# A change to a kernel

A Trainium2 kernel in raw Bass. Each change is traced through the code before it is run; then its result is given, and at the end why.

## The inputs

From the reference program:

~~~python
kernel_name = 'mk_prb_d1_jaxref_r4_58ec1c'
~~~

The reference program's inputs, by name, type and shape:

~~~text
L0_attn_inputs_q: float32 [16, 512, 256]
L0_attn_Wq: float32 [256, 256]
L0_attn_bq: float32 [256]
L0_attn_Wk: float32 [256, 256]
L0_attn_bk: float32 [256]
L0_attn_Wv: float32 [256, 256]
L0_attn_bv: float32 [256]
L0_attn_Wo: float32 [256, 256]
L0_attn_bo: float32 [256]
L0_ffn_w_in: float32 [1024, 256]
L0_ffn_w_out: float32 [256, 512]
L0_ffn_w1: float32 [1024, 256]
L0_ffn_w2: float32 [8, 256, 512]
L0_ffn_wg: float32 [2, 256]
L0_ffn_we: float32 [8, 256]
L0_ffn_gb: float32 [2]
L0_ffn_eb: float32 [8]
~~~

## The kernel

This version passes the check below. Parts that the changes do not touch are left out, as marked.

~~~python
import numpy as np
import concourse.bass as bass
from concourse import mybir
from contextlib import ExitStack
def layer_program(nc, x, w_k, w_v, w_q, w_o, w_in, w_out, w_exp, w_rt, b_q, b_v, b_k, b_o, b_rt,
                  c_ident, c_tri, c_head, c_heads, c_spread, c_row, c_part, out):
    f32, f32r, bf16, i32 = mybir.dt.float32, mybir.dt.float32r, mybir.dt.bfloat16, mybir.dt.int32
    ALU = mybir.AluOpType
    ACT = mybir.ActivationFunctionType
    AX = mybir.AxisListType.X
    P = 128
    B, S, D = 16, 512, 256
    N = B * S
    TB = S // P
    DC = D // P
    HC = 4
    E = 8
    NCLS = 12
    NSLOT = 32
    TILES = (N + NCLS * (P - 1)) // P
    NG = (TILES + TB - 1) // TB
    NT = NG * TB
    LAST_TILES = TILES - (NG - 1) * TB
    SENT = NCLS * N
    ROWS = SENT + P
    UNIT = (2 * 1024 + E * HC * D) // B
    EPS_LN, EPS_N = 1e-5, 1e-6
    xn_d = nc.dram_tensor("xn_d", (N + P, D), f32, kind="Internal").ap()
    base_d = nc.dram_tensor("base_d", (N + P, D), f32, kind="Internal").ap()
    tab_d = nc.dram_tensor("tab_d", (ROWS, 4), i32, kind="Internal").ap()
    ctx = ExitStack()
    with ctx:
        def sb(name, shape, dt):
            return ctx.enter_context(nc.sbuf_tensor(name, shape, dt))
        def sem(name):
            return ctx.enter_context(nc.semaphore(name))
        def pair(name, shape):
            return sb(name + "_hi", shape, f32r), sb(name + "_lo", shape, f32r)
        KL = D + 10
        wkv_hi, wkv_lo = pair("wkv", [P, DC, KL + D])
        wq_hi, wq_lo = pair("wq", [P, DC, D])
        win_hi, win_lo = pair("win", [P, DC, 1024])
        wout_hi, wout_lo = pair("wout", [P, HC, D])
        wexp_hi, wexp_lo = pair("wexp", [P, B * UNIT])
        wo = sb("wo", [P, DC, D], f32)
        wstage = sb("wstage", [P, UNIT], f32)
        xt = sb("xt", [P, TB, D], f32)
        res = sb("res", [P, TB, D], f32)
        xn = sb("xn", [P, TB, D], f32)
        xnT_hi, xnT_lo = pair("xnT", [P, DC, S])
        kb = sb("kb", [P, TB, D], f32)
        expt = sb("expt", [P, 2, 512], f32)
        relut = sb("relut", [P, 2, 512], f32)
        phik = sb("phik", [P, TB, D], f32)
# ... lines 55 to 58 left out
        gated = sb("gated", [P, 2, S], f32)
        h_hi, h_lo = pair("h", [P, HC, S])
        m_hi, m_lo = pair("m", [P, DC, D])
        rsplit = qn_hi[0:32, 1, :]
        ident = sb("ident", [P, P], f32)
        triones = sb("triones", [P, 2, P], bf16)
        tri_f = relut[:, 0, 0:P]
        wrt_f = relut[:, 1, 384:384 + 10 * DC].rearrange("p (c n) -> p c n", c=DC)
        head = sb("head", [P, P], f32)
        heads = sb("heads", [P, DC, 16], f32)
        spread = sb("spread", [32, DC, P], f32r)
        spread_f = relut[0:32, 0, P:3 * P].rearrange("p (c n) -> p c n", c=DC)
        NROW = 16 + 4 * NSLOT
        crow = sb("crow", [P, NROW], f32)
        cpart = sb("cpart", [P, 6], f32)
        bq = sb("bq", [P, DC], f32)
        nbq = sb("nbq", [P, DC], f32)
        bv = sb("bv", [P, DC, P], f32)
        bk = sb("bk", [P, D], f32)
        bo = sb("bo", [P, D], f32)
        brt = sb("brt", [P, 10], f32)
        stats = sb("stats", [P, TB, 6], f32)
        mv = sb("mv", [P, TB, 2], f32)
        var = sb("var", [P, TB], f32)
        mhalf = sb("mhalf", [P, TB], f32)
# ... lines 84 to 86 left out
        kvm = relut[:, 0, 0:DC * P].rearrange("p (c n) -> p c n", c=DC)
        kvT = relut[:, 1, 0:DC * P].rearrange("p (c n) -> p c n", c=DC)
        rn = sb("rn", [P, TB, 32], f32)
        lg = sb("lg", [P, TB, 10], f32)
# ... lines 91 to 104 left out
        pos_i = sb("pos_i", [P, TB], i32)
        tok = sb("tok", [P, TB], f32)
        rows = sb("rows", [P, TB, 4], i32)
        fill = relut[:, 1, 0:4 * N // P].bitcast(i32).rearrange("p (n w) -> p n w", w=4)
        cnt_i = sb("cnt_i", [P, NSLOT], i32)
        memb = sb("memb", [P, NSLOT], f32)
        memt = relut[:, 1, 256:256 + 3 * NSLOT].rearrange("p (n c) -> p n c", n=3)
# ... lines 112 to 124 left out
        part = cpart[:, 1:2]
        tok0 = cpart[:, 2:6]
        bank = [ctx.enter_context(nc.psum_tensor(f"bank{i}", [P, 512], f32)) for i in range(8)]
        setup_ld = sem("setup_ld")
        x_ld = sem("x_ld")
        w_ld = sem("w_ld")
        xn_st = sem("xn_st")
        base_st = sem("base_st")
        fill_st = sem("fill_st")
        w_split = sem("w_split")
        w_round = sem("w_round")
        fill_set = sem("fill_set")
        const_set = sem("const_set")
        passed = sem("passed")
        v_link = sem("v_link")
        g_link = sem("g_link")
        wexp_split = sem("wexp_split")
# ... lines 142 to 153 left out
        thi = sem("thi")
        v_rdy = sem("v_rdy")
        ek_rdy = sem("ek_rdy")
# ... lines 157 to 166 left out
        kb_rdy = sem("kb_rdy")
        phik_rdy = sem("phik_rdy")
# ... lines 169 to 188 left out
        res_rdy = sem("res_rdy")
# ... lines 190 to 209 left out
        def wait(e, s, n):
            if not isinstance(n, int) or n > 0:
                e.wait_ge(s, n)
        def wait_apart(e, s, n):
            wait(e, s, n)
            if not isinstance(n, int):
                e.sem_inc(passed, 1)
        def rounds(e, body, n):
            body(0, False)
            with e.Fori(1, n - 1) as i:
                body(i, False)
            body(n - 1, True)
        def flat(buf):
            return buf[:, :, :].rearrange("p t n -> p (t n)")
        def by_chunk(cols, n):
            return cols.rearrange("p (c n) -> p c n", n=n)
        stage = [
            (by_chunk(flat(kb)[:, 0:DC * D], D), w_k, wkv_hi[:, :, 0:D], wkv_lo[:, :, 0:D]),
            (wrt_f, w_rt, wkv_hi[:, :, D:KL], wkv_lo[:, :, D:KL]),
            (by_chunk(flat(kb)[:, DC * D:2 * DC * D], D), w_v, wkv_hi[:, :, KL:KL + D], wkv_lo[:, :, KL:KL + D]),
            (by_chunk(expt[:, 0, :], D), w_q, wq_hi[:, :, :], wq_lo[:, :, :]),
            (flat(phik), w_in[:, 0, :], win_hi[:, 0, :], win_lo[:, 0, :]),
            (flat(phiq), w_in[:, 1, :], win_hi[:, 1, :], win_lo[:, 1, :]),
            (by_chunk(flat(gated), D), w_out, wout_hi[:, :, :], wout_lo[:, :, :]),
        ]
        def x_rows(b):
            return x[bass.ds(b, 1), :, :].rearrange("o (t p) d -> p (o t) d", p=P)
        def rows_of(d, b):
            return d[bass.ds(b * S, S), :].rearrange("(t p) d -> p t d", p=P)
        zero_rows = wexp_lo[:, 0:D].bitcast(f32)
        def mm3(e, to, w_hi, w_lo, m_hi_, m_lo_, first_, last_, free=False):
            e.matmul(to, w_hi, m_hi_, start=first_, stop=False, skip_group_check=free)
            e.matmul(to, w_hi, m_lo_, start=False, stop=False, skip_group_check=free)
            return e.matmul(to, w_lo, m_hi_, start=False, stop=last_, skip_group_check=free)
        @block.sync
        def _(sp):
            sp.dma_start(xt[:, :, :], x[0, :, :].rearrange("(t p) d -> p t d", p=P)).then_inc(x_ld, 16)
            for to, of in ((ident[:], c_ident), (tri_f, c_tri), (head[:], c_head), (heads[:], c_heads), (spread_f, c_spread),
                           (crow[:], c_row), (cpart[:], c_part), (bq[:], b_q), (bv[:, :, :].rearrange("p c n -> p (c n)"), b_v), (bk[:], b_k), (bo[:], b_o), (brt[:], b_rt),
                           (wo[:], w_o)):
                sp.dma_start(to, of).then_inc(setup_ld, 16)
            for buf, of, _, _ in stage:
                sp.dma_start(buf, of).then_inc(setup_ld, 16)
            sp.wait_ge(fill_set, 3)
            for c in range(NCLS):
                sp.dma_start(tab_d[c * N:(c + 1) * N, :].rearrange("(p n) w -> p n w", p=P), fill[:, :, :]).then_inc(fill_st, 16)
            sp.dma_start(tab_d[SENT:ROWS, :], fill[:, 0, :]).then_inc(fill_st, 16)
            sp.dma_start(xn_d[N:N + P, :], zero_rows).then_inc(fill_st, 16)
            sp.dma_start(base_d[N:N + P, :], zero_rows).then_inc(fill_st, 16)
            def tables(g, opening):
                wait_apart(sp, tab_ld, 16 * TB * g)
                if opening:
                    sp.wait_ge(infoi_rdy, 1)
                    sp.wait_ge(fill_st, 16 * (NCLS + 3))
                at = [sp.value_load(info_i[0:1, 2, bass.ds(g * TB + t, 1)], min_val=0, max_val=SENT) for t in range(TB)]
                if opening:
                    sp.wait_ge(row_st, 16 * TB * B)
                for t in range(TB):
                    sp.dma_start(tab[:, bass.ds(g * TB + t, 1), :].rearrange("p t w -> p (t w)"),
                                 tab_d[bass.ds(at[t], P), :]).then_inc(tab_ld, 16)
            def load_store(b, last):
                wait(sp, wexp_split, b)
                sp.dma_start(wstage[:, :], w_exp[:, bass.ds(b * UNIT, UNIT)]).then_inc(w_ld, 16)
                if not last:
                    sp.wait_ge(res_rdy, b + 1)
                    sp.wait_ge(xn_rdy, b + 1)
                    sp.dma_start(xt[:, :, :], x_rows(b + 1)).then_inc(x_ld, 16)
                    sp.wait_ge(xn_rdy, b + 2)
                    sp.dma_start(rows_of(xn_d, b + 1), xn[:, :, :]).then_inc(xn_st, 16)
                else:
                    tables(0, True)
                sp.wait_ge(base_rdy, DC * (b + 1))
                sp.dma_start(rows_of(base_d, b), res[:, :, :]).then_inc(base_st, 16)
            sp.wait_ge(xn_rdy, 1)
            sp.dma_start(rows_of(xn_d, 0), xn[:, :, :]).then_inc(xn_st, 16)
            rounds(sp, load_store, B)
            with sp.Fori(1, NG) as g:
                tables(g, False)
            sp.wait_ge(xn_st, 16 * B)
            sp.wait_ge(base_st, 16 * B)
        @block.tensor
        def _(pe):
            def transposes(banks, done, free_sem, free_of, ready, ready_n):
                pe.wait_ge(ready, ready_n)
                for c in range(DC):
                    wait(pe, free_sem[c], free_of[c])
                    for t in range(TB):
                        mm = pe.transpose(bank[banks[c]][:, t * P:(t + 1) * P], xn[:, t, c * P:(c + 1) * P], ident[:, :])
                    mm.then_inc(done, 1)
            def normaliser(k):
                t, c = k // DC, k % DC
                return pe.matmul(bank[6][:, 16 * t:16 * t + 16], phiq[:, c, t * P:(t + 1) * P], khead[:, c, :],
                                 start=(c == 0), stop=(c == DC - 1))
            def hidden(j, banks, frees, w_hi, w_lo, done, beside=None, n=S):
                for half in range(2):
                    if half == 0:
                        wait(pe, frees[0][0], frees[0][1])
                    else:
                        wait(pe, frees[1][0], frees[1][1])
                    lo = half * 512 + j * P
                    for c in range(DC):
                        mm = mm3(pe, bank[banks[half]][:, 0:n], w_hi[:, c, lo:lo + P], w_lo[:, c, lo:lo + P],
                                 xnT_hi[:, c, 0:n], xnT_lo[:, c, 0:n], c == 0, c == DC - 1)
                        if beside is not None:
                            for k in range(2):
                                small = beside(4 * half + 2 * c + k)
                if beside is not None:
                    small.then_inc(nb_done, 1)
                mm.then_inc(done, 1)
            def batch(b, last):
                for t in range(TB):
# ... lines 321 to 336 left out
                                 wkv_hi[:, c, KL:KL + D], wkv_lo[:, c, KL:KL + D], t % 2 == 0 and c == 0, c == DC - 1, True)
                    if t % 2 == 1:
                        mm.then_inc(v_done, 1)
                for o in range(DC):
                    if o == 0:
                        wait(pe, mlo_rdy, b)
                    else:
                        wait(pe, base_rdy, DC * b - 1)
                    for c in range(DC):
                        mm = mm3(pe, bank[4 + o][:, :], wq_hi[:, c, o * P:(o + 1) * P], wq_lo[:, c, o * P:(o + 1) * P],
                                 xnT_hi[:, c, :], xnT_lo[:, c, :], c == 0, c == DC - 1)
                    mm.then_inc(q_done, 1)
                hidden(0, (6, 7), ((base_rdy, DC * b), (v_rdy, 2 * b + 1)), win_hi, win_lo, hid_done)
                pe.wait_ge(phik_rdy, 2 * (b + 1))
                pe.wait_ge(v_rdy, 2 * (b + 1))
                for c in range(DC):
# ... lines 353 to 361 left out
                pe.wait_ge(kvm_rdy, b + 1)
                pe.wait_ge(eq_rdy, DC * (b + 1))
                for c in range(DC):
                    mm = pe.transpose(bank[5][:, c * P:(c + 1) * P], kvm[:, c, :], ident[:, :])
                mm.then_inc(kvt_done, 1)
                pe.wait_ge(oh_rdy, b + 1)
                W = NSLOT
# ... lines 369 to 375 left out
                hidden(3, (0, 1), ((sil_rdy, HC * b + 2), (gate_rdy, HC * b + 2)), win_hi, win_lo, hid_done)
                pe.wait_ge(rn_rdy, b + 1)
                for t in range(TB):
                    mm = pe.transpose(bank[7][0:32, t * P:(t + 1) * P], rn[:, t, :], ident[:, :])
                mm.then_inc(nb_done, 1)
                pe.wait_ge(kvT_rdy, b + 1)
                pe.wait_ge(gate_rdy, HC * b + 3)
                for c in range(DC):
                    mm = pe.matmul(bank[4][:, c * D:(c + 1) * D], kvT[:, c, :], wo[:, c, :], start=True, stop=True)
# ... lines 385 to 414 left out
                for t in range(TB):
                    mm = mm3(pe, y(t), h_hi[:, 3, t * P:(t + 1) * P], h_lo[:, 3, t * P:(t + 1) * P],
                             wout_hi[:, 3, :], wout_lo[:, 3, :], False, True, True)
                    if t % 2 == 1:
                        mm.then_inc(y_done, 1)
            pe.wait_ge(const_set, 3)
            pe.wait_ge(setup_ld, 16 * (13 + len(stage)))
            transposes((2, 3), t_done, (t_done, t_done), (0, 0), xn_rdy, 1)
            pe.wait_ge(w_split, 1)
            rounds(pe, batch, B)
            w1_hi = wexp_hi[:, 0:2048].rearrange("p (c n) -> p c n", c=DC)
# ... lines 426 to 465 left out
            rounds(pe, group, NG)
        @block.scalar
        def _(act):
            act.wait_ge(setup_ld, 16 * (13 + len(stage)))
            for buf, _, hi, _ in stage:
                act.copy(hi, buf).then_inc(w_round, 1)
            def t_high(b):
                for c in range(DC):
                    act.wait_ge(t_done, DC * b + c + 1)
                    wait(act, hid_done, HC * b)
                    act.copy(xnT_hi[:, c, :], bank[2 + c][:, :]).then_inc(thi, 1)
# ... lines 477 to 480 left out
            def high(j, n, gate, hhi, cols=S):
                act.wait_ge(gate, n + 1)
                act.copy(h_hi[:, j, 0:cols], gated[:, j % 2, 0:cols]).then_inc(hhi, 1)
            def batch(b, last):
                for i in range(2):
                    act.wait_ge(v_done, 2 * b + i + 1)
                    wait(act, acc_done, b)
                    act.copy(v[:, 2 * i:2 * i + 2, :, 0:P],
                             bank[7 if i == 0 else 0][:, :].rearrange("p (t c n) -> p t c n", t=2, c=DC)).then_inc(v_rdy, 1)
                    act.wait_ge(kb_rdy, TB * b + 2 * i + 2)
                    wait(act, phiq_rdy, DC * (b - 1) + i + 1)
                    src = kb[:, 2 * i:2 * i + 2, :].rearrange("p t n -> p (t n)")
                    act.activation(expt[:, i, :], src, ACT.Relu, scale=-1.0).then_inc(neg_rdy, 1)
                    act.wait_ge(neg_rdy, 4 * b + i + 1)
                    act.activation(expt[:, i, :], expt[:, i, :], ACT.Exp, scale=-1.0).then_inc(ek_rdy, 1)
                for o in range(DC):
                    act.wait_ge(q_done, DC * b + o + 1)
                    act.wait_ge(phik_rdy, 2 * b + o + 1)
                    act.activation(expt[:, o, :], bank[4 + o][:, :], ACT.Relu, bias=nbq[:, o:o + 1], scale=-1.0).then_inc(neg_rdy, 1)
                    act.activation(relut[:, o, :], bank[4 + o][:, :], ACT.Relu, bias=bq[:, o:o + 1])
                    act.wait_ge(neg_rdy, 4 * b + o + 3)
                    act.activation(expt[:, o, :], expt[:, o, :], ACT.Exp, scale=-1.0).then_inc(eq_rdy, 1)
                act.wait_ge(lg_rdy, b + 1)
                act.activation(ex[:, :, :], lg[:, :, :], ACT.Exp).then_inc(ex_rdy, 1)
                wait(act, y_done, DC * b)
                gates = (6, 0, 3, 0)
                for j in range(HC):
                    silu(j, HC * b + j, hid_done, gates[j], hlo_rdy, sil_rdy)
                    if j == 3:
                        act.wait_ge(nb_done, 4 * b + 2)
                        act.copy(rsplit, bank[7][0:32, :]).then_inc(rhi_rdy, 1)
                        act.wait_ge(m_done, b + 1)
                        act.copy(m_hi[:, :, :].rearrange("p c n -> p (c n)"), bank[4][:, :]).then_inc(mhi_rdy, 1)
                    if j == 2:
                        act.wait_ge(kvt_done, b + 1)
                        act.wait_ge(rt_done, b + 1)
                        act.copy(kvT[:, :, :].rearrange("p c n -> p (c n)"), bank[5][:, 0:DC * P]).then_inc(kvT_rdy, 1)
                    high(j, HC * b + j, gate_rdy, hhi_rdy)
                for c in range(DC):
                    act.wait_ge(qn_rdy, DC * b + c + 1)
                    act.copy(qn_hi[:, c, :], qn[:, c, :]).then_inc(qhi_rdy, 1)
                if not last:
                    t_high(b + 1)
            t_high(0)
            act.wait_ge(fill_st, 16 * (NCLS + 3))
            rounds(act, batch, B)
            def st_high(g):
                for c in range(DC):
                    act.wait_ge(st_done, DC * g + c + 1)
                    wait(act, shid_done, HC * g)
                    act.copy(xnT_hi[:, c, :], bank[1 + c][:, :]).then_inc(sthi, 1)
# ... lines 532 to 546 left out
        def _(dve):
            LN_LINKS, RT_LINKS, RK_LINKS = 2, 25, 3
            PER = LN_LINKS + RT_LINKS + RK_LINKS
            state = [0, 0]
            def start(n):
                state[:] = n, 0
# ... lines 553 to 556 left out
            def norm(b):
                dve.wait_ge(x_ld, 16 * (b + 1))
                for t in range(TB):
                    ins = dve.bn_stats(stats[:, t, :], xt[:, t, :])
                link(ins)
                if not isinstance(b, int):
                    dve.sem_inc(passed, 1)
                for t in range(TB):
                    ins = dve.bn_aggr(mv[:, t, :], stats[:, t, :])
                link(ins)
                dve.tensor_scalar(var[:, :], mv[:, :, 1], EPS_LN, None, ALU.add).then_inc(var_rdy, 1)
            def normalise(b):
                dve.wait_ge(rstd_rdy, b + 1)
                wait(dve, xn_st, 16 * b)
                wait(dve, t_done, DC * b)
                for t in range(TB):
                    ins = dve.tensor_scalar(xn[:, t, :], xt[:, t, :], mv[:, t, 0:1], rstd[:, t:t + 1], ALU.subtract, ALU.mult)
                ins.then_inc(xn_rdy, 1)
            def t_low(b):
                for c in range(DC):
                    dve.wait_ge(thi, DC * b + c + 1)
                    dve.tensor_tensor(xnT_lo[:, c, :], bank[2 + c][:, :], xnT_hi[:, c, :].bitcast(f32), ALU.subtract).then_inc(tlo, 1)
# ... lines 579 to 587 left out
            def probabilities(b):
                dve.wait_ge(ex_rdy, b + 1)
                link(dve.tensor_tensor(gg[:, :, 1], ex[:, :, 1], ex[:, :, 0], ALU.is_gt))
                link(dve.tensor_scalar(gg[:, :, 0], gg[:, :, 1], -1.0, 1.0, ALU.mult, ALU.add))
                link(dve.tensor_tensor(gsum[:, :], ex[:, :, 0], ex[:, :, 1], ALU.add))
                g4 = gg[:, :, :].unsqueeze(3).broadcast_to([P, TB, 2, 4])
                link(dve.tensor_tensor(exs[:, :, :, :], ex[:, :, 2:10].rearrange("p t (g e) -> p t g e", g=2), g4, ALU.mult))
                link(dve.tensor_tensor(w4[:, :, :], exs[:, :, 0, :], exs[:, :, 1, :], ALU.add))
                link(dve.tensor_reduce(esum[:, :], w4[:, :, :], AX, ALU.add))
                link(dve.tensor_tensor(esum[:, :], esum[:, :], gsum[:, :], ALU.mult))
                link(dve.reciprocal(gsum[:, :], esum[:, :]))
                link(dve.tensor_tensor(w4[:, :, :], w4[:, :, :], gsum[:, :].unsqueeze(2).broadcast_to([P, TB, 4]), ALU.mult))
            def best_two(b):
                msk = pair_mask.rearrange("p (j i) -> p j i", j=4).unsqueeze(1).broadcast_to([P, TB, 4, 4])
                link(dve.tensor_tensor(cmp[:, :, :, :], wj, wi, ALU.is_gt))
                link(dve.tensor_tensor(cmq[:, :, :, :], wj, wi, ALU.is_equal))
                link(dve.tensor_tensor(cmq[:, :, :, :], cmq[:, :, :, :], msk, ALU.mult))
                link(dve.tensor_tensor(cmp[:, :, :, :], cmp[:, :, :, :], cmq[:, :, :, :], ALU.add))
                link(dve.tensor_reduce(win[:, :, :], cmp[:, :, :, :], AX, ALU.add))
                link(dve.tensor_scalar(win[:, :, :], win[:, :, :], 2.0, None, ALU.is_ge))
                link(dve.tensor_tensor(cmp[:, :, :, :], win[:, :, :].unsqueeze(3).broadcast_to([P, TB, 4, 4]),
                                       win[:, :, :].unsqueeze(2).broadcast_to([P, TB, 4, 4]), ALU.mult))
                link(dve.tensor_tensor(cmp[:, :, :, :], cmp[:, :, :, :], msk, ALU.mult))
                pr = cmp[:, :, :, :].rearrange("p t j i -> p t (j i)")
                for g in range(2):
                    ins = dve.tensor_tensor(oh[:, :, 16 * g:16 * g + 16], pr, gg[:, :, g:g + 1].broadcast_to([P, TB, 16]), ALU.mult)
                ins.then_inc(oh_rdy, 1)
# ... lines 615 to 639 left out
            def batch(b, last):
                start(LN_LINKS + PER * b)
                def k_in(t):
                    dve.wait_ge(k_done, TB * b + t + 1)
                    dve.tensor_tensor(kb[:, t, :], bank[t][:, 0:D], bk[:, :], ALU.add)
                    dve.tensor_tensor(lg[:, t, :], bank[t][:, D:KL], brt[:, :], ALU.add).then_inc(kb_rdy, 1)
                def phi_k(i):
                    dve.wait_ge(ek_rdy, 2 * b + i + 1)
                    wait(dve, acc_done, b)
                    dve.scalar_tensor_tensor(phik[:, 2 * i:2 * i + 2, :].rearrange("p t n -> p (t n)"),
                                             kb[:, 2 * i:2 * i + 2, :].rearrange("p t n -> p (t n)"), 0.0,
                                             expt[:, i, :], ALU.max, ALU.add).then_inc(phik_rdy, 1)
                for t in range(TB):
                    k_in(t)
                phi_k(0)
                logits_in(b)
                phi_k(1)
                for o in range(DC):
                    dve.wait_ge(eq_rdy, DC * b + o + 1)
                    wait(dve, nb_done, 4 * (b - 1) + 1)
                    dve.tensor_tensor(phiq[:, o, :], expt[:, o, :], relut[:, o, :], ALU.add).then_inc(phiq_rdy, 1)
                probabilities(b)
                acc = bank[2][:, 0:DC * (P + 1)].rearrange("p (c n) -> p c n", c=DC)
                dve.wait_ge(acc_done, b + 1)
                dve.tensor_copy(ksum[:, :], acc[:, :, P]).then_inc(kstep, 1)
                dve.wait_ge(kstep, 6 * b + 1)
                for c in range(DC):
# ... lines 667 to 669 left out
                for c in range(DC):
                    ins = dve.scalar_tensor_tensor(kvm[:, c, :], bv[:, c, :], ksum[:, c:c + 1], acc[:, c, 0:P],
                                                   ALU.mult, ALU.add)
                ins.then_inc(kstep, 1)
                dve.wait_ge(kstep, 6 * b + 3)
                dve.tensor_tensor(kvm[:, :, :], kvm[:, :, :], head[:, :].unsqueeze(1).broadcast_to([P, DC, P]),
                                  ALU.mult).then_inc(kvm_rdy, 1)
                wait(dve, rt_done, b)
                best_two(b)
# ... lines 679 to 719 left out
            def tile_list():
                dve.wait_ge(v_link, LN_LINKS + PER * (B - 1) + RT_LINKS + RK_LINKS)
                steps = [0]
                def step(ins):
                    ins.then_inc(t_link, 1)
                    steps[0] += 1
                    dve.wait_ge(t_link, steps[0])
# ... lines 727 to 741 left out
                step(dve.scalar_tensor_tensor(memt[:, 2, :], memt[:, 2, :], part128, memb[:, :], ALU.add, ALU.mult))
                step(dve.tensor_reduce(info[:, 0:3], memt, AX, ALU.add))
                dve.tensor_scalar(info[:, 2:3], info[:, 2:3], float(SENT), None, ALU.add).then_inc(info_rdy, 1)
            dve.wait_ge(setup_ld, 16 * (13 + len(stage)))
            dve.tensor_scalar(nbq[:, :], bq[:, :], -1.0, None, ALU.mult)
            dve.memset(triones[:, 1, :], 1.0)
            dve.memset(v[:, :, :, P:P + 1], 1.0)
            dve.tensor_copy(triones[:, 0, :], tri_f)
            dve.tensor_copy(spread[:, :, :], spread_f)
            dve.tensor_copy(run[:, :], slot_row)
            dve.tensor_copy(tok[:, :], tok0).then_inc(const_set, 1)
            dve.wait_ge(const_set, 3)
            start(0)
            norm(0)
            normalise(0)
            for n, (buf, _, hi, lo) in enumerate(stage):
                dve.wait_ge(w_round, n + 1)
                ins = dve.tensor_tensor(lo, buf, hi.bitcast(f32), ALU.subtract)
                if n == 3:
                    dve.wait_ge(thi, DC)
                    t_low(0)
            ins.then_inc(w_split, 1)
            rounds(dve, batch, B)
            def st_low(g):
                for c in range(DC):
                    dve.wait_ge(sthi, DC * g + c + 1)
                    dve.tensor_tensor(xnT_lo[:, c, :], bank[1 + c][:, :], xnT_hi[:, c, :].bitcast(f32), ALU.subtract).then_inc(stlo, 1)
# ... lines 769 to 792 left out
        def _(pool):
            pool.memset(fill[:, :, 1:4], 0).then_inc(fill_set, 1)
            pool.memset(fill[:, :, 0:1], N).then_inc(fill_set, 1)
            pool.memset(wexp_lo[:, 0:D].bitcast(f32), 0.0).then_inc(fill_set, 1)
            pool.memset(mhalf[:, :], -0.5).then_inc(const_set, 1)
            pool.memset(rows[:, :, 3:4], 0).then_inc(const_set, 1)
            pool.wait_ge(const_set, 3)
            def reciprocal_root(b):
                pool.wait_ge(var_rdy, b + 1)
                pool.tensor_tensor(rstd[:, :], var[:, :], mhalf[:, :], ALU.pow).then_inc(rstd_rdy, 1)
            def low(j, n, hhi, hlo):
                pool.wait_ge(hhi, n + 1)
                pool.tensor_tensor(h_lo[:, j, :], gated[:, j % 2, :], h_hi[:, j, :].bitcast(f32), ALU.subtract).then_inc(hlo, 1)
            def batch(b, last):
                wait(pool, base_st, 16 * b)
                pool.wait_ge(x_ld, 16 * (b + 1))
                pool.wait_ge(setup_ld, 16 * (13 + len(stage)))
                pool.tensor_tensor(res[:, :, :], xt[:, :, :], bo[:, :].unsqueeze(1).broadcast_to([P, TB, D]), ALU.add).then_inc(res_rdy, 1)
                wait_apart(pool, w_ld, 16 * (b + 1))
                pool.tensor_copy(wexp_hi[:, bass.ds(b * UNIT, UNIT)], wstage[:, :]).then_inc(g_link, 1)
                pool.wait_ge(g_link, b + 1)
                pool.tensor_tensor(wexp_lo[:, bass.ds(b * UNIT, UNIT)], wstage[:, :],
                                   wexp_hi[:, bass.ds(b * UNIT, UNIT)].bitcast(f32), ALU.subtract).then_inc(wexp_split, 1)
                low(0, HC * b, hhi_rdy, hlo_rdy)
                low(1, HC * b + 1, hhi_rdy, hlo_rdy)
                if not last:
                    reciprocal_root(b + 1)
                low(2, HC * b + 2, hhi_rdy, hlo_rdy)
                def table_out():
                    wait_apart(pool, row_rdy, b + 1)
                    for t in range(TB):
                        pool.indirect_dma_start(tab_d, bass.IndirectOffsetOnAxis(ap=pos_i[:, t:t + 1], axis=0),
                                                rows[:, t, :], None).then_inc(row_st, 16)
                if last:
                    table_out()
                low(3, HC * b + 3, hhi_rdy, hlo_rdy)
                if not last:
                    table_out()
            reciprocal_root(0)
            pool.wait_ge(fill_st, 16 * (NCLS + 3))
            rounds(pool, batch, B)
            def gather(d, to, idx, done):
                for t in range(TB):
                    pool.indirect_dma_start(to[:, t, :], None, d, bass.IndirectOffsetOnAxis(ap=idx[:, t:t + 1], axis=0)).then_inc(done, 16)
# ... lines 837 to 868 left out
def constants():
    P, D, N = 128, 256, 8192
    p = np.arange(P)
    ident = np.eye(P, dtype=np.float32)
    tri = (p[:, None] < p[None, :]).astype(np.float32)
    head = (p[:, None] // 16 == p[None, :] // 16).astype(np.float32)
    f = (np.arange(2)[None, :, None] * P + p[:, None, None]) // 16
    heads = (f == np.arange(16)[None, None, :]).astype(np.float32)
    spread = np.ascontiguousarray(np.concatenate([heads, heads], 2).transpose(2, 1, 0))
    pairs = [(g, j, i) for g in range(2) for j in range(4) for i in range(4) if j < i]
    mask = np.zeros((4, 4), np.float32)
    row, ea, eb = (np.zeros(32, np.float32) for _ in range(3))
    for n, (g, j, i) in enumerate(pairs):
        mask[j, i] = 1
        slot = 16 * g + 4 * j + i
        row[slot], ea[slot], eb[slot] = n * N, (4 * g + j) * 4 * D, (4 * g + i) * 4 * D
    crow = np.concatenate([mask.ravel(), row, ea, eb, row - 12 * N])
    crow = np.ascontiguousarray(np.broadcast_to(crow, (P, crow.size)))
    part = np.stack([p * P, p] + [t * P + p for t in range(4)], 1).astype(np.float32)
    return {"c_ident": ident, "c_tri": tri, "c_head": head, "c_heads": heads, "c_spread": spread,
            "c_row": crow, "c_part": part}
def kernel(**inputs):
    import concourse.bacc as bacc
    from concourse.bass_utils import run_bass_kernel_spmd
    a = {k: np.asarray(v) for k, v in inputs.items()}
    def chunks(w):
        k, n = w.shape
        return np.ascontiguousarray(w.reshape(k // 128, 128, n).transpose(1, 0, 2))
    def every(b):
        return np.ascontiguousarray(np.broadcast_to(b, (128, b.size)))
    w1 = chunks(a["L0_ffn_w1"].T).reshape(128, -1)
    w2 = np.ascontiguousarray(a["L0_ffn_w2"].transpose(0, 2, 1).reshape(8, 4, 128, 256).transpose(2, 0, 1, 3)).reshape(128, -1)
    arrays = {
        "x": a["L0_attn_inputs_q"],
        "w_k": chunks(a["L0_attn_Wk"]),
        "w_v": chunks(a["L0_attn_Wv"]),
        "w_q": chunks(a["L0_attn_Wq"]),
        "w_o": chunks(a["L0_attn_Wo"]),
        "w_in": chunks(a["L0_ffn_w_in"].T),
        "w_out": chunks(a["L0_ffn_w_out"].T),
        "w_exp": np.concatenate([w1, w2], 1),
        "w_rt": chunks(np.concatenate([a["L0_ffn_wg"], a["L0_ffn_we"]], 0).T),
        "b_q": np.ascontiguousarray(a["L0_attn_bq"].reshape(2, 128).T),
        "b_v": every(a["L0_attn_bv"]),
        "b_k": every(a["L0_attn_bk"]),
        "b_o": every(a["L0_attn_bo"]),
        "b_rt": every(np.concatenate([a["L0_ffn_gb"], a["L0_ffn_eb"]])),
        **constants(),
    }
    arrays = {k: np.ascontiguousarray(v) for k, v in arrays.items()}
    nc = bacc.Bacc("TRN2", target_bir_lowering=False, num_devices=1)
    args = [nc.dram_tensor(k, v.shape, mybir.dt.from_np(v.dtype), kind="ExternalInput").ap() for k, v in arrays.items()]
    args.append(nc.dram_tensor("out", (8192, 256), mybir.dt.float32, kind="ExternalOutput").ap())
    layer_program(nc, *args)
    got = run_bass_kernel_spmd(nc, [arrays], core_ids=[0]).results[0]["out"]
    return got.reshape(16, 512, 256)
~~~

## The check

Each version is built for the chip and then run in the instruction-level simulator with its race detector on. The run must end, and the outputs must be finite and agree with the reference within bounds. A version can fail by a data race, a semaphore race, a deadlock, NaN or inf, wrong values, a read of memory that it has not written, or a refusal by the build. The simulator fills memory that was never written with NaN and refuses most reads of bytes that still belong to an earlier tile.

## Change 1, to the kernel above

~~~diff
--- before.py
+++ after.py
@@ -2,8 +2,8 @@
 import concourse.bass as bass
 from concourse import mybir
 from contextlib import ExitStack
-def layer_program(nc, x, w_k, w_v, w_q, w_o, w_in, w_out, w_exp, w_rt, b_q, b_v, b_k, b_o, b_rt,
-                  c_ident, c_tri, c_head, c_heads, c_spread, c_row, c_part, out):
+def layer_program(nc, x, w_k, w_v, w_q, w_o, w_in, w_out, w_exp, w_rt, b_q, b_kl, b_vo,
+                  c_stay, c_round, out):
     f32, f32r, bf16, i32 = mybir.dt.float32, mybir.dt.float32r, mybir.dt.bfloat16, mybir.dt.int32
     ALU = mybir.AluOpType
     ACT = mybir.ActivationFunctionType
@@ -60,23 +60,25 @@
         h_hi, h_lo = pair("h", [P, HC, S])
         m_hi, m_lo = pair("m", [P, DC, D])
         rsplit = qn_hi[0:32, 1, :]
-        ident = sb("ident", [P, P], f32)
+        NROW = 16 + 4 * NSLOT
+        stay = sb("stay", [P, 2 * P + DC * 16 + NROW + 6], f32)
+        ident = stay[:, 0:P]
+        head = stay[:, P:2 * P]
+        heads = stay[:, 2 * P:2 * P + DC * 16].rearrange("p (c n) -> p c n", c=DC)
+        crow = stay[:, 2 * P + DC * 16:2 * P + DC * 16 + NROW]
+        cpart = stay[:, 2 * P + DC * 16 + NROW:]
         triones = sb("triones", [P, 2, P], bf16)
-        tri_f = relut[:, 0, 0:P]
+        round_f = relut[:, 0, 0:3 * P]
+        tri_f = round_f[:, 0:P]
         wrt_f = relut[:, 1, 384:384 + 10 * DC].rearrange("p (c n) -> p c n", c=DC)
-        head = sb("head", [P, P], f32)
-        heads = sb("heads", [P, DC, 16], f32)
         spread = sb("spread", [32, DC, P], f32r)
-        spread_f = relut[0:32, 0, P:3 * P].rearrange("p (c n) -> p c n", c=DC)
-        NROW = 16 + 4 * NSLOT
-        crow = sb("crow", [P, NROW], f32)
-        cpart = sb("cpart", [P, 6], f32)
+        spread_f = round_f[0:32, P:3 * P].rearrange("p (c n) -> p c n", c=DC)
         bq = sb("bq", [P, DC], f32)
         nbq = sb("nbq", [P, DC], f32)
-        bv = sb("bv", [P, DC, P], f32)
-        bk = sb("bk", [P, D], f32)
-        bo = sb("bo", [P, D], f32)
-        brt = sb("brt", [P, 10], f32)
+        bkl = sb("bkl", [P, KL], f32)
+        bk, brt = bkl[:, 0:D], bkl[:, D:KL]
+        bvo = sb("bvo", [P, 2 * D], f32)
+        bv, bo = bvo[:, 0:D].rearrange("p (c n) -> p c n", c=DC), bvo[:, D:2 * D]
         stats = sb("stats", [P, TB, 6], f32)
         mv = sb("mv", [P, TB, 2], f32)
         var = sb("var", [P, TB], f32)
@@ -105,7 +107,7 @@
         pos_i = sb("pos_i", [P, TB], i32)
         tok = sb("tok", [P, TB], f32)
         rows = sb("rows", [P, TB, 4], i32)
-        fill = relut[:, 1, 0:4 * N // P].bitcast(i32).rearrange("p (n w) -> p n w", w=4)
+        fill = wexp_hi[:, B * UNIT - 4 * N // P:].bitcast(i32).rearrange("p (n w) -> p n w", w=4)
         cnt_i = sb("cnt_i", [P, NSLOT], i32)
         memb = sb("memb", [P, NSLOT], f32)
         memt = relut[:, 1, 256:256 + 3 * NSLOT].rearrange("p (n c) -> p n c", n=3)
@@ -125,16 +127,21 @@
         part = cpart[:, 1:2]
         tok0 = cpart[:, 2:6]
         bank = [ctx.enter_context(nc.psum_tensor(f"bank{i}", [P, 512], f32)) for i in range(8)]
-        setup_ld = sem("setup_ld")
+        kv_w_ld = sem("kv_w_ld")
+        q_w_ld = sem("q_w_ld")
+        in_w_ld = sem("in_w_ld")
+        out_w_ld = sem("out_w_ld")
         x_ld = sem("x_ld")
         w_ld = sem("w_ld")
         xn_st = sem("xn_st")
         base_st = sem("base_st")
         fill_st = sem("fill_st")
+        w_round = sem("w_round")
         w_split = sem("w_split")
-        w_round = sem("w_round")
+        ffn_split = sem("ffn_split")
         fill_set = sem("fill_set")
         const_set = sem("const_set")
+        pool_set = sem("pool_set")
         passed = sem("passed")
         v_link = sem("v_link")
         g_link = sem("g_link")
@@ -214,6 +221,8 @@
             wait(e, s, n)
             if not isinstance(n, int):
                 e.sem_inc(passed, 1)
+        def first_row(b):
+            return isinstance(b, int) and b == 0
         def rounds(e, body, n):
             body(0, False)
             with e.Fori(1, n - 1) as i:
@@ -223,20 +232,22 @@
             return buf[:, :, :].rearrange("p t n -> p (t n)")
         def by_chunk(cols, n):
             return cols.rearrange("p (c n) -> p c n", n=n)
-        stage = [
+        stage_kv = [
             (by_chunk(flat(kb)[:, 0:DC * D], D), w_k, wkv_hi[:, :, 0:D], wkv_lo[:, :, 0:D]),
             (wrt_f, w_rt, wkv_hi[:, :, D:KL], wkv_lo[:, :, D:KL]),
             (by_chunk(flat(kb)[:, DC * D:2 * DC * D], D), w_v, wkv_hi[:, :, KL:KL + D], wkv_lo[:, :, KL:KL + D]),
-            (by_chunk(expt[:, 0, :], D), w_q, wq_hi[:, :, :], wq_lo[:, :, :]),
+        ]
+        stage_q = [(by_chunk(expt[:, 0, :], D), w_q, wq_hi[:, :, :], wq_lo[:, :, :])]
+        stage_in = [
             (flat(phik), w_in[:, 0, :], win_hi[:, 0, :], win_lo[:, 0, :]),
             (flat(phiq), w_in[:, 1, :], win_hi[:, 1, :], win_lo[:, 1, :]),
-            (by_chunk(flat(gated), D), w_out, wout_hi[:, :, :], wout_lo[:, :, :]),
         ]
+        stage_out = [(by_chunk(flat(gated), D), w_out, wout_hi[:, :, :], wout_lo[:, :, :])]
         def x_rows(b):
             return x[bass.ds(b, 1), :, :].rearrange("o (t p) d -> p (o t) d", p=P)
         def rows_of(d, b):
             return d[bass.ds(b * S, S), :].rearrange("(t p) d -> p t d", p=P)
-        zero_rows = wexp_lo[:, 0:D].bitcast(f32)
+        zero_rows = wexp_lo[:, B * UNIT - D:].bitcast(f32)
         def mm3(e, to, w_hi, w_lo, m_hi_, m_lo_, first_, last_, free=False):
             e.matmul(to, w_hi, m_hi_, start=first_, stop=False, skip_group_check=free)
             e.matmul(to, w_hi, m_lo_, start=False, stop=False, skip_group_check=free)
@@ -244,12 +255,13 @@
         @block.sync
         def _(sp):
             sp.dma_start(xt[:, :, :], x[0, :, :].rearrange("(t p) d -> p t d", p=P)).then_inc(x_ld, 16)
-            for to, of in ((ident[:], c_ident), (tri_f, c_tri), (head[:], c_head), (heads[:], c_heads), (spread_f, c_spread),
-                           (crow[:], c_row), (cpart[:], c_part), (bq[:], b_q), (bv[:, :, :].rearrange("p c n -> p (c n)"), b_v), (bk[:], b_k), (bo[:], b_o), (brt[:], b_rt),
-                           (wo[:], w_o)):
-                sp.dma_start(to, of).then_inc(setup_ld, 16)
-            for buf, of, _, _ in stage:
-                sp.dma_start(buf, of).then_inc(setup_ld, 16)
+            def loads(done, pairs, stage):
+                for to, of in [(buf, of) for buf, of, _, _ in stage] + pairs:
+                    sp.dma_start(to, of).then_inc(done, 16)
+            loads(kv_w_ld, [(stay[:, :], c_stay)], stage_kv)
+            loads(q_w_ld, [(bkl[:, :], b_kl), (bq[:, :], b_q), (round_f, c_round)], stage_q)
+            loads(in_w_ld, [], stage_in)
+            loads(out_w_ld, [(bvo[:, :], b_vo), (wo[:, :, :], w_o)], stage_out)
             sp.wait_ge(fill_set, 3)
             for c in range(NCLS):
                 sp.dma_start(tab_d[c * N:(c + 1) * N, :].rearrange("(p n) w -> p n w", p=P), fill[:, :, :]).then_inc(fill_st, 16)
@@ -294,7 +306,7 @@
                 for c in range(DC):
                     wait(pe, free_sem[c], free_of[c])
                     for t in range(TB):
-                        mm = pe.transpose(bank[banks[c]][:, t * P:(t + 1) * P], xn[:, t, c * P:(c + 1) * P], ident[:, :])
+                        mm = pe.transpose(bank[banks[c]][:, t * P:(t + 1) * P], xn[:, t, c * P:(c + 1) * P], ident)
                     mm.then_inc(done, 1)
             def normaliser(k):
                 t, c = k // DC, k % DC
@@ -337,6 +349,8 @@
                                  wkv_hi[:, c, KL:KL + D], wkv_lo[:, c, KL:KL + D], t % 2 == 0 and c == 0, c == DC - 1, True)
                     if t % 2 == 1:
                         mm.then_inc(v_done, 1)
+                if first_row(b):
+                    pe.wait_ge(w_split, 2)
                 for o in range(DC):
                     if o == 0:
                         wait(pe, mlo_rdy, b)
@@ -346,6 +360,9 @@
                         mm = mm3(pe, bank[4 + o][:, :], wq_hi[:, c, o * P:(o + 1) * P], wq_lo[:, c, o * P:(o + 1) * P],
                                  xnT_hi[:, c, :], xnT_lo[:, c, :], c == 0, c == DC - 1)
                     mm.then_inc(q_done, 1)
+                if first_row(b):
+                    pe.wait_ge(ffn_split, 2)
+                    pe.wait_ge(const_set, 1)
                 hidden(0, (6, 7), ((base_rdy, DC * b), (v_rdy, 2 * b + 1)), win_hi, win_lo, hid_done)
                 pe.wait_ge(phik_rdy, 2 * (b + 1))
                 pe.wait_ge(v_rdy, 2 * (b + 1))
@@ -362,7 +379,7 @@
                 pe.wait_ge(kvm_rdy, b + 1)
                 pe.wait_ge(eq_rdy, DC * (b + 1))
                 for c in range(DC):
-                    mm = pe.transpose(bank[5][:, c * P:(c + 1) * P], kvm[:, c, :], ident[:, :])
+                    mm = pe.transpose(bank[5][:, c * P:(c + 1) * P], kvm[:, c, :], ident)
                 mm.then_inc(kvt_done, 1)
                 pe.wait_ge(oh_rdy, b + 1)
                 W = NSLOT
@@ -376,8 +393,11 @@
                 hidden(3, (0, 1), ((sil_rdy, HC * b + 2), (gate_rdy, HC * b + 2)), win_hi, win_lo, hid_done)
                 pe.wait_ge(rn_rdy, b + 1)
                 for t in range(TB):
-                    mm = pe.transpose(bank[7][0:32, t * P:(t + 1) * P], rn[:, t, :], ident[:, :])
+                    mm = pe.transpose(bank[7][0:32, t * P:(t + 1) * P], rn[:, t, :], ident)
                 mm.then_inc(nb_done, 1)
+                if first_row(b):
+                    pe.wait_ge(out_w_ld, 16 * 3)
+                    pe.wait_ge(ffn_split, 3)
                 pe.wait_ge(kvT_rdy, b + 1)
                 pe.wait_ge(gate_rdy, HC * b + 3)
                 for c in range(DC):
@@ -417,8 +437,7 @@
                              wout_hi[:, 3, :], wout_lo[:, 3, :], False, True, True)
                     if t % 2 == 1:
                         mm.then_inc(y_done, 1)
-            pe.wait_ge(const_set, 3)
-            pe.wait_ge(setup_ld, 16 * (13 + len(stage)))
+            pe.wait_ge(kv_w_ld, 16 * 4)
             transposes((2, 3), t_done, (t_done, t_done), (0, 0), xn_rdy, 1)
             pe.wait_ge(w_split, 1)
             rounds(pe, batch, B)
@@ -466,9 +485,9 @@
             rounds(pe, group, NG)
         @block.scalar
         def _(act):
-            act.wait_ge(setup_ld, 16 * (13 + len(stage)))
-            for buf, _, hi, _ in stage:
-                act.copy(hi, buf).then_inc(w_round, 1)
+            def high_parts(stage):
+                for buf, _, hi, _ in stage:
+                    act.copy(hi, buf).then_inc(w_round, 1)
             def t_high(b):
                 for c in range(DC):
                     act.wait_ge(t_done, DC * b + c + 1)
@@ -482,6 +501,9 @@
                 act.wait_ge(gate, n + 1)
                 act.copy(h_hi[:, j, 0:cols], gated[:, j % 2, 0:cols]).then_inc(hhi, 1)
             def batch(b, last):
+                if first_row(b):
+                    act.wait_ge(w_split, 2)
+                    act.wait_ge(const_set, 1)
                 for i in range(2):
                     act.wait_ge(v_done, 2 * b + i + 1)
                     wait(act, acc_done, b)
@@ -521,8 +543,13 @@
                     act.copy(qn_hi[:, c, :], qn[:, c, :]).then_inc(qhi_rdy, 1)
                 if not last:
                     t_high(b + 1)
+            act.wait_ge(kv_w_ld, 16 * 4)
+            high_parts(stage_kv)
+            act.wait_ge(q_w_ld, 16 * 4)
+            high_parts(stage_q)
             t_high(0)
-            act.wait_ge(fill_st, 16 * (NCLS + 3))
+            act.wait_ge(in_w_ld, 16 * 2)
+            high_parts(stage_in)
             rounds(act, batch, B)
             def st_high(g):
                 for c in range(DC):
@@ -641,8 +668,8 @@
                 start(LN_LINKS + PER * b)
                 def k_in(t):
                     dve.wait_ge(k_done, TB * b + t + 1)
-                    dve.tensor_tensor(kb[:, t, :], bank[t][:, 0:D], bk[:, :], ALU.add)
-                    dve.tensor_tensor(lg[:, t, :], bank[t][:, D:KL], brt[:, :], ALU.add).then_inc(kb_rdy, 1)
+                    dve.tensor_tensor(kb[:, t, :], bank[t][:, 0:D], bk, ALU.add)
+                    dve.tensor_tensor(lg[:, t, :], bank[t][:, D:KL], brt, ALU.add).then_inc(kb_rdy, 1)
                 def phi_k(i):
                     dve.wait_ge(ek_rdy, 2 * b + i + 1)
                     wait(dve, acc_done, b)
@@ -660,6 +687,8 @@
                     dve.tensor_tensor(phiq[:, o, :], expt[:, o, :], relut[:, o, :], ALU.add).then_inc(phiq_rdy, 1)
                 probabilities(b)
                 acc = bank[2][:, 0:DC * (P + 1)].rearrange("p (c n) -> p c n", c=DC)
+                if first_row(b):
+                    dve.wait_ge(out_w_ld, 16 * 3)
                 dve.wait_ge(acc_done, b + 1)
                 dve.tensor_copy(ksum[:, :], acc[:, :, P]).then_inc(kstep, 1)
                 dve.wait_ge(kstep, 6 * b + 1)
@@ -672,7 +701,7 @@
                                                    ALU.mult, ALU.add)
                 ins.then_inc(kstep, 1)
                 dve.wait_ge(kstep, 6 * b + 3)
-                dve.tensor_tensor(kvm[:, :, :], kvm[:, :, :], head[:, :].unsqueeze(1).broadcast_to([P, DC, P]),
+                dve.tensor_tensor(kvm[:, :, :], kvm[:, :, :], head.unsqueeze(1).broadcast_to([P, DC, P]),
                                   ALU.mult).then_inc(kvm_rdy, 1)
                 wait(dve, rt_done, b)
                 best_two(b)
@@ -742,25 +771,29 @@
                 step(dve.scalar_tensor_tensor(memt[:, 2, :], memt[:, 2, :], part128, memb[:, :], ALU.add, ALU.mult))
                 step(dve.tensor_reduce(info[:, 0:3], memt, AX, ALU.add))
                 dve.tensor_scalar(info[:, 2:3], info[:, 2:3], float(SENT), None, ALU.add).then_inc(info_rdy, 1)
-            dve.wait_ge(setup_ld, 16 * (13 + len(stage)))
-            dve.tensor_scalar(nbq[:, :], bq[:, :], -1.0, None, ALU.mult)
+            def low_parts(stage, n):
+                for buf, _, hi, lo in stage:
+                    n += 1
+                    dve.wait_ge(w_round, n)
+                    ins = dve.tensor_tensor(lo, buf, hi.bitcast(f32), ALU.subtract)
+                ins.then_inc(w_split, 1)
             dve.memset(triones[:, 1, :], 1.0)
             dve.memset(v[:, :, :, P:P + 1], 1.0)
+            start(0)
+            norm(0)
+            normalise(0)
+            low_parts(stage_kv, 0)
+            t_low(0)
+            low_parts(stage_q, len(stage_kv))
+            dve.wait_ge(q_w_ld, 16 * 4)
+            dve.wait_ge(kv_w_ld, 16 * 4)
+            dve.tensor_scalar(nbq[:, :], bq[:, :], -1.0, None, ALU.mult)
             dve.tensor_copy(triones[:, 0, :], tri_f)
             dve.tensor_copy(spread[:, :, :], spread_f)
             dve.tensor_copy(run[:, :], slot_row)
             dve.tensor_copy(tok[:, :], tok0).then_inc(const_set, 1)
-            dve.wait_ge(const_set, 3)
-            start(0)
-            norm(0)
-            normalise(0)
-            for n, (buf, _, hi, lo) in enumerate(stage):
-                dve.wait_ge(w_round, n + 1)
-                ins = dve.tensor_tensor(lo, buf, hi.bitcast(f32), ALU.subtract)
-                if n == 3:
-                    dve.wait_ge(thi, DC)
-                    t_low(0)
-            ins.then_inc(w_split, 1)
+            dve.wait_ge(const_set, 1)
+            dve.wait_ge(w_split, 2)
             rounds(dve, batch, B)
             def st_low(g):
                 for c in range(DC):
@@ -793,10 +826,10 @@
         def _(pool):
             pool.memset(fill[:, :, 1:4], 0).then_inc(fill_set, 1)
             pool.memset(fill[:, :, 0:1], N).then_inc(fill_set, 1)
-            pool.memset(wexp_lo[:, 0:D].bitcast(f32), 0.0).then_inc(fill_set, 1)
-            pool.memset(mhalf[:, :], -0.5).then_inc(const_set, 1)
-            pool.memset(rows[:, :, 3:4], 0).then_inc(const_set, 1)
-            pool.wait_ge(const_set, 3)
+            pool.memset(zero_rows, 0.0).then_inc(fill_set, 1)
+            pool.memset(mhalf[:, :], -0.5).then_inc(pool_set, 1)
+            pool.memset(rows[:, :, 3:4], 0).then_inc(pool_set, 1)
+            pool.wait_ge(pool_set, 2)
             def reciprocal_root(b):
                 pool.wait_ge(var_rdy, b + 1)
                 pool.tensor_tensor(rstd[:, :], var[:, :], mhalf[:, :], ALU.pow).then_inc(rstd_rdy, 1)
@@ -806,8 +839,7 @@
             def batch(b, last):
                 wait(pool, base_st, 16 * b)
                 pool.wait_ge(x_ld, 16 * (b + 1))
-                pool.wait_ge(setup_ld, 16 * (13 + len(stage)))
-                pool.tensor_tensor(res[:, :, :], xt[:, :, :], bo[:, :].unsqueeze(1).broadcast_to([P, TB, D]), ALU.add).then_inc(res_rdy, 1)
+                pool.tensor_tensor(res[:, :, :], xt[:, :, :], bo.unsqueeze(1).broadcast_to([P, TB, D]), ALU.add).then_inc(res_rdy, 1)
                 wait_apart(pool, w_ld, 16 * (b + 1))
                 pool.tensor_copy(wexp_hi[:, bass.ds(b * UNIT, UNIT)], wstage[:, :]).then_inc(g_link, 1)
                 pool.wait_ge(g_link, b + 1)
@@ -819,6 +851,8 @@
                     reciprocal_root(b + 1)
                 low(2, HC * b + 2, hhi_rdy, hlo_rdy)
                 def table_out():
+                    if first_row(b):
+                        pool.wait_ge(fill_st, 16 * (NCLS + 3))
                     wait_apart(pool, row_rdy, b + 1)
                     for t in range(TB):
                         pool.indirect_dma_start(tab_d, bass.IndirectOffsetOnAxis(ap=pos_i[:, t:t + 1], axis=0),
@@ -829,7 +863,15 @@
                 if not last:
                     table_out()
             reciprocal_root(0)
-            pool.wait_ge(fill_st, 16 * (NCLS + 3))
+            for n, (buf, _, hi, lo) in enumerate(stage_in):
+                pool.wait_ge(w_round, len(stage_kv) + len(stage_q) + n + 1)
+                pool.tensor_tensor(lo, buf, hi.bitcast(f32), ALU.subtract).then_inc(ffn_split, 1)
+            pool.wait_ge(out_w_ld, 16 * 3)
+            for buf, _, hi, lo in stage_out:
+                pool.tensor_copy(hi, buf).then_inc(pool_set, 1)
+                pool.wait_ge(pool_set, 3)
+                pool.tensor_tensor(lo, buf, hi.bitcast(f32), ALU.subtract).then_inc(ffn_split, 1)
+            pool.wait_ge(ffn_split, 3)
             rounds(pool, batch, B)
             def gather(d, to, idx, done):
                 for t in range(TB):
@@ -883,10 +925,12 @@
         slot = 16 * g + 4 * j + i
         row[slot], ea[slot], eb[slot] = n * N, (4 * g + j) * 4 * D, (4 * g + i) * 4 * D
     crow = np.concatenate([mask.ravel(), row, ea, eb, row - 12 * N])
-    crow = np.ascontiguousarray(np.broadcast_to(crow, (P, crow.size)))
-    part = np.stack([p * P, p] + [t * P + p for t in range(4)], 1).astype(np.float32)
-    return {"c_ident": ident, "c_tri": tri, "c_head": head, "c_heads": heads, "c_spread": spread,
-            "c_row": crow, "c_part": part}
+    crow = np.broadcast_to(crow, (P, crow.size))
+    part = np.stack([p * P, p] + [t * P + p for t in range(4)], 1)
+    stay = np.concatenate([ident, head, heads.reshape(P, -1), crow, part], 1)
+    pad = np.zeros((P - 32, 2 * P))
+    other = np.concatenate([tri, np.concatenate([spread.reshape(32, -1), pad])], 1)
+    return {"c_stay": stay.astype(np.float32), "c_round": other.astype(np.float32)}
 def kernel(**inputs):
     import concourse.bacc as bacc
     from concourse.bass_utils import run_bass_kernel_spmd
@@ -909,10 +953,8 @@
         "w_exp": np.concatenate([w1, w2], 1),
         "w_rt": chunks(np.concatenate([a["L0_ffn_wg"], a["L0_ffn_we"]], 0).T),
         "b_q": np.ascontiguousarray(a["L0_attn_bq"].reshape(2, 128).T),
-        "b_v": every(a["L0_attn_bv"]),
-        "b_k": every(a["L0_attn_bk"]),
-        "b_o": every(a["L0_attn_bo"]),
-        "b_rt": every(np.concatenate([a["L0_ffn_gb"], a["L0_ffn_eb"]])),
+        "b_kl": every(np.concatenate([a["L0_attn_bk"], a["L0_ffn_gb"], a["L0_ffn_eb"]])),
+        "b_vo": every(np.concatenate([a["L0_attn_bv"], a["L0_attn_bo"]])),
         **constants(),
     }
     arrays = {k: np.ascontiguousarray(v) for k, v in arrays.items()}
~~~

### Trace

1. Hunks in order.
   - Signature: constants arrive as `c_stay`, `c_round`; biases as `b_kl`, `b_vo`.
   - `stay` holds ident, head, heads, crow and cpart; `round_f` is `relut[:, 0, 0:384]`; `bkl` and `bvo` replace the bias tiles.
   - `fill` moves to the end of `wexp_hi`, `zero_rows` to the end of `wexp_lo`.
   - Semaphores: `setup_ld` splits into `kv_w_ld`, `q_w_ld`, `in_w_ld`, `out_w_ld`; `ffn_split` and `pool_set` are new.
   - `first_row` is added; `stage` splits into four lists; SP's `loads` regroups the DMAs.
   - PE: `ident` becomes an AP; first-row waits are added; the opening waits for `kv_w_ld` 64.
   - ACT: `high_parts` in three groups; first-row waits; the `fill_st` wait is removed.
   - DVE: `low_parts` for kv and q only; setup is reordered; a first-row `out_w_ld` wait is added.
   - Pool: its own memset semaphore, the low parts of `stage_in`, both parts of `stage_out`, and `fill_st` moved into `table_out`.
   - Host: `constants` and the bias arrays are concatenated.

2. Shapes. `stay` is 256 + 32 + 144 + 6 = 438 columns. The host joins 128 + 128 + 32 + 144 + 6 = 438, in the same order. `c_round` is 128 + 256 = 384 columns, with `spread` (32, 2, 128) flattened to 256 columns and padded by 96 rows. `bkl` is 256 + 10 = 266. `bvo` is bv then bo, as on the host. These agree, and the tile space is nearly unchanged.

3. Load counts. `kv_w_ld` receives 3 stage loads + `stay` = 4, so 64. `q_w_ld` receives 1 + 3 = 4. `in_w_ld` receives 2, `out_w_ld` receives 1 + 2 = 3. Every wait asks for the full total: 64, 64, 32, 48. The Trainium skill's page on DMA says that only the full count means that all data has landed, and no wait uses a partial one.

4. Moved fill. `UNIT` is 10240 / 16 = 640, so `fill` occupies columns 9984 to 10239 of `wexp_hi`, inside unit 15 (9600 to 10239). SP reads it after `fill_set` 3. Could Pool's unit 15 copy overwrite it early? Batch 0's `table_out` runs `pool.wait_ge(fill_st, 16 * (NCLS + 3))`, which is 240, and batch 15 follows it. `zero_rows` is covered by the same line. ACT's dropped `fill_st` wait guarded `relut`, which no longer holds `fill`.

5. `relut` and `expt` staging. ACT overwrites both in batch 0. Its new lines `act.wait_ge(w_split, 2)` and `act.wait_ge(const_set, 1)` come first. `w_split` 2 follows DVE's low parts of `wrt_f` and of the `expt` weights. `const_set` 1 follows the copies of `tri_f` and `spread_f`, and also `nbq`. This closes the two aliases.

6. Startup order. DVE's `norm(0)` needs `x_ld`; Pool supplies `rstd_rdy` after `pool_set` 2; PE transposes after `kv_w_ld` 64 and `xn_rdy` 1. ACT makes `w_round` 3, then 4, then `t_high(0)`, then 5 and 6. DVE waits 1 to 3, then `thi` 1 and 2, then `w_round` 4. Pool waits 5 and 6. No producer precedes its own consumer's signal, so there is no cycle here. DVE's dropped wait for Pool's memsets is replaced transitively, since `rstd_rdy` comes after `pool_set` 2.

7. Weights into PE. `w_split` 1 now comes before `t_low(0)`. Whether the k matmuls wait on `tlo` is in left-out lines 321 to 336, and is not guessed. `wq` is covered by `pe.wait_ge(w_split, 2)`; `win` by `pe.wait_ge(ffn_split, 2)`, placed ahead of `hidden(0, ...)`; `wout` by `ffn_split` 3.

8. Staging in `phik`. `stage_in` loads `w_in[:, 0, :]` into `flat(phik)`. Its readers are ACT (`act.copy(hi, buf)`, `w_round` 5) and now Pool: `pool.wait_ge(w_round, len(stage_kv) + len(stage_q) + n + 1)`, which is 5, then `pool.tensor_tensor(lo, buf, hi.bitcast(f32), ALU.subtract).then_inc(ffn_split, 1)`. Formerly DVE read it itself, before its own batch 0 on one queue. Does anything now hold DVE's batch 0 write of `phik` until Pool's read ends?

9. DVE batch 0 by hand: `dve.wait_ge(const_set, 1)`, `dve.wait_ge(w_split, 2)`, then `k_in(0)` to `k_in(3)` with `k_done` 1 to 4, then `phi_k(0)`: `dve.wait_ge(ek_rdy, 2 * b + i + 1)` is 1, and `wait(dve, acc_done, b)` is skipped for b = 0. It then writes `phik[:, 0:2, :]`, half of the bytes Pool reads. No wait on `ffn_split` stands there.

10. Is the order supplied through `ek_rdy`? ACT increments it after `v_done` 1, `kb_rdy` 2 and its own `neg_rdy`. The diff puts the only added ACT batch waits on `w_split` and `const_set`. ACT has completed the `stage_in` copies, but having made the copies only permits Pool to start. PE reaches `v_done` before its `ffn_split` wait, which stands after the q loop. `kb_rdy` is DVE's own. `ffn_split` is a new name, so any wait on it would appear in the diff: PE at 2 and 3, Pool at 3, nowhere else. The left-out PE lines before `v_done` are unchanged, so they cannot name it. The Pool signals before these reads are `fill_set`, `pool_set` 1 and 2 and `rstd_rdy` 1, and none covers the read.

11. Does PE's later wait help the second half? `phi_k(1)` needs `ek_rdy` 2, again from `v_done` 2 and `kb_rdy` 4, both ahead of that wait. So Pool's read of `phik` and DVE's write of it are unordered. The overview page of the Trainium skill says engines run in parallel and synchronize only through semaphores, and calls unsynchronized access to one memory a real hazard. The suspicion of step 8 follows through to a data race.

12. `phiq`, which stages `w_in[:, 1, :]`, shows it too. DVE writes it after `eq_rdy` 1 and 2. ACT raises those from `q_done` and `phik_rdy`; PE increments `q_done` before `pe.wait_ge(ffn_split, 2)`. Pool's second low part is again not in the chain.

13. `gated`: Pool's copy and subtract read it after `out_w_ld` 48. `hidden(0, ...)` waits only for `ffn_split` 2, and `ffn_split` 3 is asked for by PE just ahead of the `kvT` work. The lines that write `gated` are left out, so this place is not decided here.

14. Remaining operands. Pool's subtract into f32r and its copy into `wout_hi` have the form of its existing `wexp` instructions and stay in SBUF. `pool.wait_ge(pool_set, 3)` follows the two memsets and one copy. `bo` is read after `out_w_ld` 48, and `bv` after DVE's own `out_w_ld` wait. `bk` and `brt` follow `q_w_ld` 64 on DVE. These close.

15. Ranking. The missing edge between Pool's reads of the staged `w_in` halves and DVE's first writes of `phik` and `phiq` exists on every schedule; whether values are damaged depends on timing, but the race detector looks for the missing order. Counts, shapes and startup show no hang or refusal. The forecast is a data race, first on `phik` in batch 0.

Verdict before the run: it fails with a data race (chance of passing: 5 in 100).

### Result

The version failed with a data race.

~~~text
RaceCondition: Single-core race (core 0)
WRITE(phik) without proper synchronization with prior op READ(phik) which is Pool instruction #12, but this WRITE is only synchronized with Pool instructions through #11.
Prior Instruction I-3732 :  PL TensorTensor wait:S[w_round]>=5 out=[dt.float32r@win_lo_set:[[2048, 128], [1, 1024]]] in=[dt.float32@phik_set:[[1024, 128], [1, 1024]], dt.float32@win_hi_set:[[2048, 128], [1, 1024]]] op=AluOpType.subtract  update:S[ffn_split]++1
Current Instruction I-3002 : DVE TensorScalarPtr wait:S[ek_rdy]>=1 out=[dt.float32@phik_set:[[1024, 128], [1, 512]]] in=[dt.float32@kb_set:[[1024, 128], [1, 512]], 0, dt.float32@expt_set:[[1024, 128], [1, 512]]] op0=AluOpType.max reverse0=False op1=AluOpType.add reverse1=False apply_transpose=False is_tensor_scalar_addr=False is_scalar_tensor_tensor=True is_tensor_tensor_scan=False negate_second_output=False  update:S[phik_rdy]++1
~~~

## Trying a fix

Steps 8 to 11 found this: the READ is Pool instruction #12, raising `ffn_split` to 1; the WRITE is `phi_k(0)`, waiting for `ek_rdy` 1. DVE needs `ffn_split` before it. Asking for 3 also covers step 12's `phiq` and, likely, step 13's `gated`.

~~~diff
--- before.py
+++ after.py
@@ -679,4 +679,6 @@
                 for t in range(TB):
                     k_in(t)
+                if first_row(b):
+                    dve.wait_ge(ffn_split, 3)
                 phi_k(0)
                 logits_in(b)
~~~

`ffn_split` 3 comes after all of Pool's reads of the weights staged in `phik`, `phiq` and `gated`. Pool reaches it from `w_round` 5 and 6 and `out_w_ld` 48, which need DVE only up to `norm(0)` and `normalise(0)`, so no cycle arises. ACT follows through `phik_rdy`. The remaining risk is in left-out lines: the `tlo` wait in PE's batch and the writers of `gated`. A pass is expected. Chance of passing: 88 in 100.

The patched version passed the check.

The pass bears out the missing order; the patched version was not run on a chip. The patch cures the fault, but orders more than `phik` needs: DVE's `phi_k(0)` also waits for Pool's `w_out` subtract, giving up that overlap. Waiting for 1 there and for 2 ahead of the `phiq` loop would order only those two buffers; `gated` would then need its own wait for 3 before its first write, wherever the left-out lines put that. This narrower form was not run. That 3 serves `gated` is a guess at left-out writers, and no run tested its cover of `phiq` or `gated` alone.

## Why change 1 failed

The deciding rule comes from the Trainium skill's overview: engines synchronize only through semaphores, and unsynchronized access to one memory is a real hazard. Before the change DVE did the subtract itself, and PE waited for `w_split` 1, raised after the last stage's subtract, before batch 0; `k_done` and `phi_k` came after it. On a chip `win_lo` could be computed from overwritten weights and give wrong values (not run).

The trace in hindsight. The forecast of a data race, first on `phik`, was right; steps 8 to 11 decided it. Step 12 named a second race, on `phiq`; no run reported it, and the patched version orders that write too, since it follows `phi_k(0)` on DVE. Step 13 left `gated` open because its writers are left out; a race there is likely but not shown. Step 7 left the wait on `tlo` open as unprinted; the later pass makes a fault there unlikely.

To carry over. When the reading of a staging buffer moves to another engine, follow the semaphore chain of the buffer's next writer back and check that it includes that engine's completed read, not merely the signal that let the read start.
